# A change to a kernel

A Trainium2 kernel in Tile. Each change is traced through the code before it is run; then its result is given, and at the end why.

## The inputs

From the reference program:

~~~python
kernel_name = 'mk_adj_resnorm_d4_adj_64_1e2c82'
~~~

The reference program's inputs, by name, type and shape:

~~~text
x: float32 [16, 1024, 64]
adj: float32 [16, 1024, 1024]
nodemask: bool [16, 1024]
L0_gnn_W1: float32 [64, 128]
L0_gnn_b1: float32 [128]
L0_gnn_W2: float32 [128, 64]
L0_gnn_b2: float32 [64]
L1_gnn_W: float32 [3, 64, 64]
L1_gnn_b: float32 [3, 64]
L1_gnn_gamma: float32 [3, 64]
L1_gnn_beta: float32 [3, 64]
L2_gnn_W_neighbors: float32 [64, 64]
L2_gnn_W_self: float32 [64, 64]
L2_gnn_bias: float32 [1, 64]
~~~

## The kernel

This version passes the check below. Parts that the changes do not touch are left out, as marked.

~~~python
import itertools
from contextlib import ExitStack
import concourse.bass as bass
import concourse.tile as tile
from concourse import mybir
from concourse.bass import ds, ts
from concourse.masks import make_identity
from concourse._compat import with_exitstack
F32 = mybir.dt.float32
F16 = mybir.dt.float16
BF16 = mybir.dt.bfloat16
U8 = mybir.dt.uint8
U16 = mybir.dt.uint16
I32 = mybir.dt.int32
AF = mybir.ActivationFunctionType
ALU = mybir.AluOpType
AX = mybir.AxisListType
P = 128
T_THRESH = 10.0
MAGIC = 1.5 * 2.0**23
EPS = 1e-5
BIG = 2.0**60
TURN = 2
S = 6
NB, F = 64, 16
KC = 4
G8 = 8
@with_exitstack
def gnn_stack(
# ... lines 30 to 49 left out
):
    nc = tc.nc
    B, N, C = x.shape
    H = W1.shape[1]
    L = gW.shape[0]
    T = N // P
    HALF = N // 2
    V = nc.vector
    const = ctx.enter_context(tc.tile_pool(name="const", bufs=1))
    graph = ctx.enter_context(tc.tile_pool(name="graph", bufs=1))
    sorts = ctx.enter_context(tc.tile_pool(name="sorts", bufs=2))
    dil = ctx.enter_context(tc.tile_pool(name="dil", bufs=1))
    big = ctx.enter_context(tc.tile_pool(name="big", bufs=2))
    prod = ctx.enter_context(tc.tile_pool(name="prod", bufs=2))
    wts = ctx.enter_context(tc.tile_pool(name="wts", bufs=6))
    work = ctx.enter_context(tc.tile_pool(name="work", bufs=2))
    lay = ctx.enter_context(tc.tile_pool(name="lay", bufs=1))
    strm = ctx.enter_context(tc.tile_pool(name="strm", bufs=3))
    small = ctx.enter_context(tc.tile_pool(name="small", bufs=2))
    dram = ctx.enter_context(tc.tile_pool(name="dram", bufs=2, space=bass.MemoryType.DRAM))
    dram1 = ctx.enter_context(tc.tile_pool(name="dram1", bufs=1, space=bass.MemoryType.DRAM))
    ps_x = ctx.enter_context(tc.tile_pool(name="ps_x", bufs=3, space=bass.MemoryType.PSUM))
    ps_e = ctx.enter_context(tc.tile_pool(name="ps_e", bufs=3, space=bass.MemoryType.PSUM))
    ps_f = ctx.enter_context(tc.tile_pool(name="ps_f", bufs=1, space=bass.MemoryType.PSUM))
    ps_l = ctx.enter_context(tc.tile_pool(name="ps_l", bufs=1, space=bass.MemoryType.PSUM))
    def bank(pool, name, dt=F32):
        return pool.tile([P, 512 if dt == F32 else 1024], dt, tag="b", name=name)
    ident = const.tile([P, P], F32, name="ident")
    make_identity(nc, ident)
    ident16 = const.tile([P, P], F16, name="ident16")
    V.tensor_copy(ident16, ident)
    offdiag = const.tile([P, P], F16, name="offdiag")
    V.tensor_scalar(offdiag, ident, -1.0, 1.0, ALU.mult, ALU.add)
    one16 = const.tile([P, 2], F16, name="one16")
    V.memset(one16, 1.0)
    by_s = const.tile([P, 4, S], F32, name="by_s")
# ... lines 86 to 89 left out
    prows = []
    for i in range(2):
        t = const.tile([P, N], F16, name=f"prow{i}")
        nc.gpsimd.memset(t, 0.0)
        prows.append(t)
    mask8 = const.tile([P, B, T], U8, name="mask8")
    nc.sync.dma_start(out=mask8, in_=maskT)
    steps_in = [dram1.tile([TURN, P, C // 2, 2, 2, F], F16, name=f"steps{i}") for i in range(2)]
    rows_in = [dram1.tile([5, C, N], F16, name=f"rows{i}") for i in range(2 * TURN)]
    nosync = mybir.DependencyInfo(mybir.DependencyClass.NoSync, mybir.DependencyReason.DATA)
    before = {}
    def link(engine, ins):
        ins = getattr(ins, "ins", ins)
        if engine in before:
            tc.add_manual_dep(ins, before[engine].name, nosync, reason="in order")
        before[engine] = ins
    def transpose(out, in_, id_):
        link("PE", nc.tensor.transpose(out, in_, id_))
    def matmul(*args, **kw):
        link("PE", nc.tensor.matmul(*args, **kw))
# ... lines 110 to 113 left out
        def __init__(self, engine, name):
            self.engine, self.name = engine, name
        def __getattr__(self, op):
            call = getattr(self.engine, op)
            def do(*args, **kw):
                ins = call(*args, **kw)
                if Ordered.on:
                    link(self.name, ins)
                    if self.name == "DVE":
                        self.count(op, args[0])
                return ins
            return do
        def count(self, op, out):
            n = 1
            for d in out.shape[1:]:
                n *= d
            half = out.dtype in (F16, BF16)
            ns = dict(tensor_tensor_scan=2.1, scalar_tensor_tensor=1.05).get(op)
            if ns is None:
                ns = 0.53 if half else 1.05
                if op == "tensor_scalar":
                    ns /= 2
            Ordered.through = max(Ordered.through, Ordered.now) + 150 + ns * n
    V, A = Ordered(nc.vector, "DVE"), Ordered(nc.scalar, "ACT")
    waiting = []
    def later(*calls):
        item = list(calls)
        waiting.append(item)
        return item
    def finish(item):
        while item:
            item.pop(0)()
    def some_later():
        for item in waiting:
            if item:
                item.pop(0)()
        waiting[:] = [item for item in waiting if item]
    PE, PEV, PEN, PENV, HOLD, KEEP = "p", "pv", "pn", "pnv", "ph", "h"
    def pairs(a, k, j):
        v = a.rearrange("p (b s) -> p b s", s=2 * k)
        if j == k:
            return v[:, :, 0:k].unsqueeze(2), v[:, :, k : 2 * k].unsqueeze(2)
        v = v[:, :, j : 2 * k - j].rearrange("p b (g c s) -> p b g c s", c=2, s=j)
        return v[:, :, :, 0], v[:, :, :, 1]
    def ends(a, k, j):
        (ps, pn), (es, _) = a.ap
        return bass.AP(
            a.tensor, a.offset,
            [[ps, pn], [2 * k * es, N // (2 * k)], [(2 * k - j) * es, 2], [es, j]],
        )
    def kept_of(a, k, j):
        n = HALF if j == k else HALF // k * (k - j)
        return a[:, 0:n], a[:, 0:n].rearrange("p (b g s) -> p b g s", b=N // (2 * k), s=j)
    def slot(name):
        t = sorts.tile([P, 2 * N], F16, tag="s", name=name)
        return t.bitcast(F32), t[:, 0:N], t[:, N : 2 * N]
    def steps():
        k = 1
        while k < N:
            j = k
            while j:
                yield k, j
                j //= 2
            k *= 2
    swaps = [
        dram1.tile([P, HALF], F16, name=f"swaps{i}") for i, _ in enumerate(steps())
    ]
    def ranks_of(rows, alone):
        def extra(name):
            if not alone:
                return slot(name)
            t = strm.tile([P, N], F32, tag="a", name=name)
            h = t.bitcast(F16)
            return t, h[:, 0:N], h[:, N : 2 * N]
        ii = extra("ii")[0].bitcast(I32)
        nc.gpsimd.iota(ii, pattern=[[1, N]], base=0, channel_multiplier=0)
        _, r, d = slot("sr")
        V.tensor_copy(r, ii)
        spare = d
        for (k, j), kept in zip(reversed(list(steps())), reversed(swaps)):
            m = sorts.tile([P, HALF], F16, tag="m", name="m", bufs=2)
# ... lines 195 to 199 left out
            def kept_part(df=df, mf=mf):
                V.tensor_tensor(df, df, mf, ALU.mult)
            def both_sides(lo=lo, hi=hi, dv=dv):
                V.tensor_tensor(lo, lo, dv, ALU.add)
                V.tensor_tensor(hi, hi, dv, ALU.subtract)
            rest = later(kept_part, both_sides)
            yield
            finish(rest)
        def keep(y, a):
            for u in range(TURN):
                nc.sync.dma_start(out=rows[u][y], in_=a[u * C : (u + 1) * C, :])
        _, bj, f = extra("sb")
        V.tensor_scalar(bj, r, 1.0 / F, 1536.0 - 15.0 / 32.0, ALU.mult, ALU.add)
        V.tensor_scalar(bj, bj, -1536.0, None, ALU.add)
        keep(0, bj)
        V.tensor_scalar(f, bj, -float(F), None, ALU.mult)
        V.tensor_tensor(f, f, r, ALU.add)
        yield
        for y, cond, top in ((1, ALU.is_lt, 13.0), (3, ALU.is_ge, 23.0)):
            e, t = r, spare
            V.tensor_scalar(t, f, 10.0, 1024.0, cond, ALU.mult)
            V.tensor_scalar(e, f, -1.0, top, ALU.mult, ALU.add)
            V.tensor_tensor(e.bitcast(U16), e, t, ALU.mult)
            keep(y, e)
            if y == 1:
                V.tensor_tensor(t, e, bj, ALU.mult)
                keep(2, t)
            yield
    def sort_pair(b, rows, found, alone=False):
        v, _, _ = slot("sv")
        for u in range(TURN):
            for c2 in range(2):
                q0 = (u * 2 + c2) * (C // 2)
                nc.sync.dma_start(
# ... lines 234 to 236 left out
        for (k, j), kept in zip(steps(), swaps):
            v2, _, _ = slot("sv")
            m = sorts.tile([P, HALF], F16, tag="m", name="m", bufs=2)
# ... lines 240 to 256 left out
        t = small.tile([P, 6], F32, tag="span", name="span")
        bits = small.tile([P, 3], I32, tag="bits", name="bits")
# ... lines 259 to 269 left out
        scaled, _, _ = slot("sv")
# ... lines 271 to 273 left out
        back = dram.tile([P, 2], F32, name="back")
# ... lines 275 to 282 left out
        down, _, _ = slot("sv")
        V.tensor_copy(down[:, 0:F], scaled[:, 0:F])
        V.tensor_tensor(down[:, F:N], scaled[:, F:N], scaled[:, 0 : N - F], ALU.subtract)
        step, _, _ = slot("sv")
        V.tensor_tensor(step[:, 0 : N - 1], down[:, 0 : N - 1], down[:, 1:N], ALU.subtract)
        firsts, lasts = (a.rearrange("p (b f) -> p b f", f=F) for a in (down, step))
        V.tensor_scalar(lasts[:, :, F - 1 : F], firsts[:, :, 0:1], -1.0, None, ALU.mult)
        yield
        both = sorts.tile([P, 2 * N], F16, tag="s", name="sv")
# ... lines 292 to 304 left out
        if not alone:
            yield "4"
            yield from ranks_of(rows, False)
    def load_rows(rows, gr):
        for k in range(KC):
            nc.sync.dma_start(
                out=prows[gr % 2][32 * k : 32 * k + 10],
                in_=rows.rearrange("y (c q) n -> q y c n", c=2)[KC * gr + k],
            )
    def dilate(g, found):
        mk = small.tile([P, T], F32, tag="mk", name="mk")
        V.tensor_copy(mk, mask8[:, g, :])
        den = small.tile([P, 2, T], F32, tag="den", name="den", bufs=3)
        vt = graph.tile([P, T, N], F16, tag="vt", name="vt", bufs=2)
        def block_of(t):
            a = []
            for h in range(2):
                a.append(strm.tile([P, HALF], F32, tag="da", name="da", bufs=2))
                nc.sync.dma_start(out=a[h], in_=adj[g, ts(t, P), ts(h, HALF)])
            return a
        a = block_of(0)
        yield
        for t in range(T):
            sc = dil.tile([P, 2 * N], F16, tag="d", name="sc")
# ... lines 329 to 341 left out
            sk = small.tile([P, 5], F32, tag="sk", name="sk")
            G = nc.gpsimd
# ... lines 344 to 356 left out
            def edges(q=q, nb=nb):
                V.tensor_tensor(q, q, nb, ALU.mult)
            def own(q=q[:, ts(t, P)]):
                V.scalar_tensor_tensor(q, ident16, 0.25, q, ALU.mult, ALU.add)
            rest = later(edges, own)
# ... lines 362 to 384 left out
        rd = dram.tile([S, N], F16, name="rd")
        wd = dram.tile([S, N], F16, name="wd", bufs=3)
# ... lines 387 to 394 left out
        def wide_of(i):
            return by_s[:, i].unsqueeze(1).to_broadcast([P, T, S])
        pos = small.tile([P, T, S], F32, tag="pos", name="pos", bufs=1)
        nb1 = small.tile([P, T], F32, tag="nb1", name="nb1", bufs=1)
        rw = small.tile([P, T, 2 * S], F16, tag="rw", name="rw", bufs=1)
# ... lines 400 to 412 left out
        sc = dil.tile([P, 2 * N], F16, tag="d", name="sc")
# ... lines 414 to 416 left out
        found.append((vt, rd, wd, den))
    def mm(out, lhsT, rhs, start, stop, group=None):
        kw = {}
        if group is not None:
            kw = dict(tile_position=(0, 32 * group))
        matmul(out, lhsT=lhsT, rhs=rhs, start=start, stop=stop, skip_group_check=True, **kw)
    def quarters(a):
        return [(k, a[32 * k : 32 * k + 32]) for k in range(KC)]
    def word_part(gr, xw, k, part, alone=False):
        xi, t = part // 2, part % 2 * 4
        pa = bank(ps_x, "pa")
        for i in range(4):
            mm(
                pa[:, ts(i, P)], prows[gr % 2][:, ts(t + i, P)],
                words_by[:, k, xi * P : xi * P + P], True, True,
            )
        half = xw[:, xi, t : t + 4].rearrange("p t m -> p (t m)")
        if xi:
            A.activation(half, pa, AF.Abs)
        elif alone:
            V.tensor_scalar(half, pa, 0.0, 1.0, ALU.max, ALU.min)
        else:
            A.activation(half, pa, AF.Relu, bias=1.0, scale=-1.0)
    def word_end(xw, xi):
        whole = xw[:, xi].rearrange("p t m -> p (t m)")
        A.activation(whole, whole, AF.Relu, bias=1.0, scale=-1.0)
    def counts(vt, words, h, cc, dw):
        hs = ts(h, HALF)
        for k in range(KC):
            xw = words[k]
            x1 = bank(ps_x, "x1")
            for j in range(T):
                mm(x1, xw[:, 0, j], vt[:, j, hs], j == 0, j == T - 1)
                if j == T - 1:
                    A.activation(cc[:, k], x1, AF.Copy, bias=1024.0)
                yield
            x2 = bank(ps_x, "x2")
            for j in range(T):
                mm(x2, xw[:, 1, j], vt[:, j, hs], j == 0, j == T - 1)
                if j == T - 1:
                    A.activation(dw[:, 1, k], x2, AF.Copy)
                yield
                if j == 5:
                    mm(x1, neg16, cc[:, k], False, True)
                    A.activation(dw[:, 0, k], x1, AF.Copy, bias=1024.0)
                    yield
    class Unit:
        def __init__(self, gi, gr, h):
            self.gi, self.gr, self.h, self.hs = gi, gr, h, ts(h, HALF)
            self.mt, self.pr, self.q, self.pv, self.val = {}, {}, {}, {}, {}
            self.cc = big.tile([P, KC, HALF], F16, tag="cc", name="cc")
            self.dw = big.tile([P, 2, KC, HALF], F16, tag="dw", name="dw")
        def masks(self, s):
            mt = big.tile([P, KC, HALF], F16, tag="mt", name="mt", bufs=5)
            r = self.gi["rB"][s][:, self.hs]
            V.tensor_tensor(
                mt, self.cc, r.unsqueeze(1).to_broadcast([P, KC, HALF]), ALU.is_le
            )
            self.mt[s] = mt
        def products(self, s):
            mt = self.mt[s]
            pr = prod.tile([P, 2, KC * HALF], F16, tag="p", name="pr")
            V.tensor_tensor(
                pr,
                mt.rearrange("p k n -> p (k n)").unsqueeze(1).to_broadcast([P, 2, KC * HALF]),
                self.dw.rearrange("p a k n -> p a (k n)"), ALU.mult,
            )
            self.pr[s] = pr
        def words(self, s):
            pw, pr = bank(ps_e, "pw"), self.pr.pop(s)
            for k, o in quarters(pw):
                mm(o, subr[:, s, 32 * k : 32 * k + 32], rcs[self.gi["g"] % 2][:, self.hs], True, False, k)
            for a in range(2):
                for k, o in quarters(pw):
                    mm(o, red[:, a], pr[:, a, ts(k, HALF)], False, a == 1, k)
            q = work.tile([P, HALF], F16, tag="qq", name="qq")
            A.activation(q, pw, AF.Copy)
            self.q[s] = q
        def ranks(self, s):
            pv, q = bank(ps_e, "pv"), self.q.pop(s)
            for k, o in quarters(pv):
                mm(o, lead[:, 32 * k : 32 * k + 32], q, True, True, k)
            A.activation(pv, pv, AF.Relu, bias=thr, scale=BIG)
            self.pv[s] = pv
        def steps(self, s):
            pv, mt = self.pv.pop(s), self.mt.pop(s)
            for i in range(2):
                for k, o in quarters(pv):
                    mm(o, self.gi["txw"][:, KC * self.gr + k, i], mt[:, k], False, i == 1, k)
            val = work.tile([P, HALF], F32, tag="val", name="val", bufs=6)
            A.activation(val, pv, AF.Relu, scale=-1.0)
            return val
    def row_of(i):
        return 32 * (i % 4) + 8 * (i // 4)
    class Sums:
        def __init__(self, gi, gr):
            self.gi, self.gr, self.val = gi, gr, []
        def add(self, i):
            if i == 0:
                self.fc = bank(ps_f, "fc")
            f0 = 24 - 8 * i
            for j, val in enumerate(self.val):
                mm(self.fc[32 * j : 32 * j + 32], fin[:, f0 : f0 + 32], val, i == 0, i == 2, j)
            self.val = []
        def store(self):
            v = work.tile([P, HALF], F32, tag="sv", name="v", bufs=1)
            A.copy(v, self.fc)
            nc.sync.dma_start(out=self.gi["aggd"][self.gr], in_=v)
    def wide(name, tag=None, bufs=1):
        return lay.tile([P, HALF], F32, tag=tag or name, name=name, bufs=bufs)
    last_graph = []
    def stay_warm(n):
        for _ in range(n if last_graph else 0):
            matmul(
                bank(ps_x, "warm"), lhsT=ident16, rhs=rcs[0][:, 0:HALF], start=True, stop=True
            )
    def normalized(yT, name):
        yield PE
        pc = bank(ps_l, "pc")
        for t in range(T // 2):
            matmul(
                pc[:, ts(t, P)], lhsT=yT[:, ts(t, P)], rhs=center, start=True, stop=True
            )
        sq = wide("sq", tag="hw")
        A.activation(sq, pc, AF.Square)
        stay_warm(16)
        yield KEEP
        var = small.tile([P, T], F32, tag="var", name="var")
        V.tensor_reduce(var, sq.rearrange("p (t c) -> p t c", c=C), axis=AX.X, op=ALU.add)
        V.tensor_scalar(var, var, 1.0 / C, EPS, ALU.mult, ALU.add)
        rstd = small.tile([P, T], F32, tag="rstd", name="rstd")
        nc.gpsimd.tensor_tensor(rstd, var, neghalf, ALU.pow)
        yield KEEP
        dst = wide(name, tag="node")
        V.tensor_tensor(
            dst.rearrange("p (t c) -> p t c", c=C), pc.rearrange("p (t c) -> p t c", c=C),
            rstd.unsqueeze(2).to_broadcast([P, T, C]), ALU.mult,
        )
        return dst
    def turned(src):
        pt = bank(ps_l, "pt")
        for t in range(T // 2):
            transpose(pt[:, ts(t, P)], src[:, ts(t, P)], ident)
        return pt
    def block(src, j):
        o = (j % (T // 2)) * P + (j // (T // 2)) * C
        return src[:, o : o + C]
    def along(lhs, source, tiles=()):
        tiles = list(tiles)
        def fetch(n):
            for j in range(len(tiles), min(len(tiles) + n, T)):
                tiles.append(strm.tile([P, N], F32, tag="a", name="a"))
                nc.sync.dma_start(out=tiles[j], in_=source(j))
# ... lines 570 to 585 left out
    def flat(a):
        return a.rearrange("p h c -> p (h c)")
    def halves_in(dst, src):
        for h in range(2):
            nc.sync.dma_start(out=dst[h * C : (h + 1) * C], in_=src(h))
    def degrees(g, deg):
        def half_of(i):
            ac = strm.tile([P, HALF], F32, tag="ac", name="ac", bufs=1)
            j, h = divmod(i, 2)
            nc.sync.dma_start(out=ac, in_=adjT[g, ts(j, P), ts(h, HALF)])
            return ac
# ... lines 597 to 603 left out
    def held(g):
        tiles = []
        for i in range(6):
            t = wts.tile([P, 2, T, P], F16, tag="xw", name="xw").rearrange("p x t m -> p (x t m)")
            tiles.append(t.bitcast(F32))
        for i in range(2):
            t = big.tile([P, KC, HALF], F16, tag="cc", name="cc").rearrange("p k n -> p (k n)")
            tiles.append(t.bitcast(F32))
        for i in range(2):
            t = big.tile([P, 2, KC, HALF], F16, tag="dw", name="dw")
            t = t.rearrange("p a k n -> p (a k n)").bitcast(F32)
            tiles += [t[:, 0:N], t[:, N : 2 * N]]
        for i in range(2):
            t = prod.tile([P, 2, KC * HALF], F16, tag="p", name="pr")
# ... lines 618 to 624 left out
    def layers(g, aggd, wd, least, den, deg, rows=(), columns=()):
# ... lines 626 to 633 left out
        inv = dram.tile([2, N], F32, name="inv")
        x0 = wide("x0", tag="xa")
        halves_in(x0, lambda h: xT[g, :, ts(h, HALF)])
        mt = small.tile([P, HALF], U8, tag="mt", name="mt", bufs=1)
# ... lines 638 to 646 left out
        for i in range(S // 2):
            a = strm.tile([P, N], F32, tag="a", name="v").rearrange("p (s n) -> p s n", s=2)
# ... lines 649 to 654 left out
        byt = small.tile([3 * T, P], F32, tag="byt", name="byt", bufs=1)
# ... lines 656 to 681 left out
        py = bank(ps_l, "py")
# ... lines 683 to 692 left out
        x1 = wide("x1", tag="xa")
# ... lines 694 to 716 left out
        x2 = yield from normalized(y, "x2")
# ... lines 718 to 737 left out
        pa = yield from along(x3, lambda j: adjT[g, ts(j, P), :], columns)
# ... lines 739 to 749 left out
    def rows_of(g):
        return rows_in[g % (2 * TURN)]
    def sort_of(i, found, alone=False):
        rows = [rows_of(i * TURN + u) for u in range(TURN)]
        return sort_pair(i * TURN, rows, found, alone)
    def all_of(gen):
        for _ in gen:
            pass
    PLACE, BUSY, LATE = 2900, 4500, 4
    class Spread:
# ... lines 760 to 762 left out
        def __init__(self, gen, steps, first, end, wait=LATE):
            self.gen, self.steps, self.first, self.end, self.done = gen, steps, first, end, 0
            self.wait = wait
            self.next, self.held = "", 0
        def step(self, place):
            kind = self.next
            if "p" in kind:
# ... lines 770 to 780 left out
            if "v" in kind or ("h" in kind and "h" not in self.next):
                Spread.closed = place + 1
        def ready(self, place):
            if "h" in self.next:
                return place >= self.held + (2 if "p" in self.next else 1)
            if self.next[:1].isdigit() and place < self.held + int(self.next[0]):
                return False
            late = self.late(place)
            if late < 0 or (late < self.wait and Ordered.through - Ordered.now > BUSY):
                return False
            return "p" not in self.next or (
# ... lines 792 to 794 left out
            )
        def at(self, place):
            last = place + 1 >= self.end
            while self.gen is not None and (last or self.ready(place)):
                if "p" in self.next:
                    if Spread.taken and not last:
                        return
                    while Spread.owner not in (None, self):
                        Spread.owner.step(place)
                self.step(place)
        def late(self, place):
            if "h" in self.next:
                return self.end
            return place + 1 - self.first - (self.done + 1) * (self.end - self.first) / self.steps
    ROWS = 146
    SLOTS, n_sort = 2 * G8 * S, len(swaps)
    sorted_, parts, infos = [], [], {}
    def info(g):
        vt, rd, wd, den = parts.pop()
        infos[g] = dict(g=g, vt=vt, rd=rd, wd=wd, den=den, rB={})
        xs, back = sorted_[g // TURN]
        u = g % TURN
        least = small.tile([P, 2], F32, tag="least", name="least", bufs=3)
        for h in range(2):
            nc.sync.dma_start(out=least[h * C : (h + 1) * C], in_=back[u * C : (u + 1) * C])
        txw = graph.tile([P, C // 2, 2, 2, F], F16, tag="txw", name="txw", bufs=2)
        nc.sync.dma_start(
            out=txw.rearrange("p q i c f -> p (q i c f)"),
            in_=xs[u].rearrange("p q i c f -> p (q i c f)"),
        )
        nc.sync.dma_start(out=rcs[g % 2][0:S], in_=rd)
        infos[g].update(least=least, txw=txw)
    def units():
        for g in range(B):
            for gr in range(G8):
                for h in range(2):
                    yield g, gr, h
    all_units = list(units())
    n_units = len(all_units)
    def load_rank(g, s):
        r = graph.tile([P, N], F16, tag=f"rB{s}", name="rB")
        nc.sync.dma_start(out=r, in_=infos[g]["rd"][s].partition_broadcast(P))
        infos[g]["rB"][s] = r
    sorting, dilating = sort_of(0, sorted_, True), dilate(0, parts)
    Ordered.on = True
    for i, what in enumerate(sorting):
        if i == 0:
            onerow = strm.tile([P, N], F32, tag="a", name="onerow").bitcast(F16)[0:C, 0:N]
            nc.gpsimd.memset(onerow, 1.0)
            for r in rows_in:
                nc.sync.dma_start(out=r[4], in_=onerow)
            nothing = strm.tile([P, N], F32, tag="a", name="nothing").bitcast(F16)
            nc.gpsimd.memset(nothing, 0.0)
            for r in steps_in:
                for u in range(TURN):
# ... lines 850 to 856 left out
    all_of(dilating)
    Ordered.on, Ordered.through = False, 0
    neg16 = const.tile([P, P], F16, name="neg16")
    V.tensor_scalar(neg16, ident, -1.0, None, ALU.mult)
    ones = const.tile([P, P], F32, name="ones")
    nc.gpsimd.memset(ones, 1.0)
    neghalf = const.tile([P, T], F32, name="neghalf")
    nc.gpsimd.memset(neghalf, -0.5)
    icol = const.tile([P, 8], I32, name="icol")
    col = const.tile([P, 32], F32, name="col")
    def column(i):
        return col[:, i : i + 1]
    nc.gpsimd.iota(icol[:, 0:1], pattern=[[0, 1]], base=0, channel_multiplier=1)
# ... lines 870 to 872 left out
    PCOL, PHALF, PBLK = column(0), column(1), column(2)
    PODD, PF = column(3), column(4)
    V.scalar_tensor_tensor(PODD, PHALF, -2.0, PCOL, ALU.mult, ALU.add)
    V.scalar_tensor_tensor(PF, PBLK, -16.0, PCOL, ALU.mult, ALU.add)
    PEVEN = column(5)
    V.tensor_scalar(PEVEN, PODD, -1.0, 1.0, ALU.mult, ALU.add)
    def iota16(t, pattern):
        i = strm.tile([P, N], I32, tag="a", name="ioti")
        nc.gpsimd.iota(i[:, 0:P], pattern=pattern, base=0, channel_multiplier=0)
        V.tensor_copy(t, i[:, 0:P])
        return t
    setup = strm.tile([P, N], F32, tag="a", name="setup").bitcast(F16)
    iota_bb = iota16(setup[:, 0:P], [[1, NB], [0, 2]]).rearrange("p (b c) -> p b c", c=2)
    iota_f = iota16(setup[:, P : 2 * P], [[0, P // F], [1, F]])
    iota_c = iota16(setup[:, 2 * P : 3 * P], [[1, P // F], [0, F]])
    iota_w = iota16(setup[:, 3 * P : 4 * P], [[1, P]])
    lead = const.tile([P, P], F16, name="lead")
    sgn = column(7)
    V.tensor_scalar(sgn, PF, 9.0, 2.0, ALU.is_equal, ALU.mult)
    V.tensor_scalar(sgn, sgn, -1.0, None, ALU.add)
    lt = setup[:, 4 * P : 5 * P]
# ... lines 894 to 905 left out
    red = const.tile([P, 2, 32], F16, name="red")
# ... lines 907 to 911 left out
    subr = const.tile([P, S, P], F16, name="subr")
    fin = const.tile([P, 56], F32, name="fin")
# ... lines 914 to 939 left out
    qparts = const.tile([P, 3], F32, name="qparts")
# ... lines 941 to 943 left out
    by_row = strm.tile([P, N], F32, tag="a", name="by_row")[:, 0 : S * P]
# ... lines 945 to 954 left out
    rcs = []
    for i in range(2):
        t = const.tile([P, N], F16, name=f"ranks{i}")
# ... lines 958 to 961 left out
    scales = const.tile([P, 32], F32, name="scales")
# ... lines 963 to 967 left out
    base16 = const.tile([P, 1], F16, name="base16")
# ... lines 969 to 975 left out
    words_of = setup[:, 5 * P : 7 * P].rearrange("p (x b c) -> p x b c", x=2, c=2)
    pi = column(26)
    V.scalar_tensor_tensor(pi, column(8), -32.0, PCOL, ALU.mult, ALU.add)
    pw_ = const.tile([P, 8], F32, name="pw_")
    for y in range(5):
        V.tensor_scalar(pw_[:, 6:7], pi, 2.0 * y, None, ALU.is_equal)
        V.tensor_scalar(
            pw_[:, y : y + 1], pi, 2.0 * y + 1.0, pw_[:, 6:7], ALU.is_equal, ALU.add
        )
    slope, level = column(27), column(28)
    V.scalar_tensor_tensor(slope, pw_[:, 1:2], -2.0, pw_[:, 4:5], ALU.mult, ALU.add)
    V.scalar_tensor_tensor(level, pw_[:, 2:3], 2.0, pw_[:, 1:2], ALU.mult, ALU.add)
    V.tensor_tensor(level, level, pw_[:, 0:1], ALU.subtract)
    V.tensor_scalar(words_of[:, 0], iota_bb, slope, level, ALU.mult, ALU.add)
    V.tensor_scalar(slope, pw_[:, 4:5], -1.0, None, ALU.mult)
    V.tensor_tensor(level, pw_[:, 0:1], pw_[:, 4:5], ALU.add)
    V.tensor_tensor(level, level, pw_[:, 3:4], ALU.subtract)
    V.tensor_scalar(words_of[:, 1], iota_bb, slope, level, ALU.mult, ALU.add)
    for c2, mine in enumerate((PEVEN, PODD)):
        V.tensor_scalar(words_of[:, :, :, c2], words_of[:, :, :, c2], mine, None, ALU.mult)
    words_by = const.tile([P, KC, 2 * P], F16, name="words_by")
    nc.gpsimd.memset(words_by, 0.0)
    for k in range(KC):
        r = slice(32 * k, 32 * k + 32)
        V.tensor_copy(words_by[r, k], words_of[r].rearrange("p x b c -> p (x b c)"))
    load_rows(rows_of(0), 0)
    load_rows(rows_of(0), 1)
    words = {0: {}}
    for k in range(KC):
        words[0][k] = wts.tile([P, 2, T, P], F16, tag="xw", name="xw")
        for part in range(4):
            word_part(0, words[0][k], k, part, True)
        word_end(words[0][k], 1)
    all_of(sorting)
    info(0)
    for s in range(S):
        load_rank(0, s)
    def words_at(place):
        nq, at = divmod(place + 6, 4 * S)
        nq += 1
        k, j = divmod(at, 6)
        if nq >= B * G8:
            return
        if j == 0:
            words.setdefault(nq, {})[k] = wts.tile([P, 2, T, P], F16, tag="xw", name="xw")
        xi, j = divmod(j, 3)
        if j < 2:
            word_part(nq, words[nq][k], k, 2 * xi + j)
        else:
            word_end(words[nq][k], xi)
    live = {}
    def unit_of(u):
        g, gr, h = all_units[u]
        live[u] = Unit(infos[g], gr, h)
        return live[u], counts(infos[g]["vt"], words[g * G8 + gr], h, live[u].cc, live[u].dw)
    _, counting = unit_of(0)
    all_of(counting)
    live[0].masks(0)
    w1 = const.tile([P, 2, H], F32, name="w1")
    gw = const.tile([P, L, 2, C], F32, name="gw")
    wn = const.tile([P, 2, C], F32, name="wn")
    ws = const.tile([P, 2, C], F32, name="ws")
# ... lines 1038 to 1045 left out
    w2 = const.tile([H, C], F32, name="w2")
    nc.sync.dma_start(out=w2, in_=W2)
    vcol = const.tile([P, 3 + 3 * L], F32, name="vcol")
# ... lines 1049 to 1057 left out
    def vec(i):
        return vcol[:, i : i + 1]
    center = const.tile([P, P], F32, name="center")
# ... lines 1061 to 1064 left out
    for place in range(-6, 0):
        words_at(place)
    _, counting = unit_of(1)
    all_of(itertools.islice(counting, 68 // S))
    pairs_of, background, resident = {}, [], ()
    for y in range(n_units * S + S + 2):
        Ordered.on = y < n_units * S
        u, i = divmod(y, S)
        g, z = divmod(y, SLOTS)
        running = u < n_units
        if running and z == 0:
            infos[g]["aggd"] = dram.tile([G8, P, HALF], F32, name="aggd")
            deg = small.tile([P, 3, T], F32, tag="deg", name="deg")
            base = 2 * SLOTS * g
            if g == 0 and TURN < B:
                background.append(
                    Spread(sort_of(1, sorted_), 2 * n_sort + 12, 0, base + 2 * SLOTS + ROWS)
                )
            if g + 1 < B:
                background.append(Spread(dilate(g + 1, parts), 64, base, base + 168))
            background.append(
                Spread(degrees(g, deg), 2 * T + 2, base, base + 184)
# ... lines 1087 to 1107 left out
        q, p = divmod(y, 2 * S)
        nq = q + 1
        if running and p == 2 and nq + 1 < B * G8:
            load_rows(rows_of((nq + 1) // G8), (nq + 1) % G8)
        nu, sixth = divmod(y + 1, S)
        nu += 1
        if sixth == 0 and nu < n_units:
            _, counting = unit_of(nu)
        v, s = divmod(y + 1, S)
        if v < n_units:
            live[v].masks(s)
            some_later()
        v, s = divmod(y, S)
# ... lines 1121 to 1123 left out
        for half in range(2):
            if running:
# ... lines 1126 to 1128 left out
                if g % TURN and place == base + ROWS and g + 3 < B:
                    background.append(
                        Spread(
                            sort_of((g + 3) // TURN, sorted_), 2 * n_sort + 12, place,
                            place + 4 * SLOTS,
                        )
                    )
# ... lines 1136 to 1140 left out
            if running:
                words_at(2 * y + half)
            if nu < n_units:
                n = 2 * sixth + half
                all_of(itertools.islice(counting, 68 * (n + 1) // 12 - 68 * n // 12))
        if nu < n_units and sixth == S - 1:
            all_of(counting)
        if z >= SLOTS - S + 2 and g + 1 < B:
            load_rank(g + 1, z - (SLOTS - S + 2))
        if z < 2 and 0 < g < B:
            load_rank(g, S - 2 + z)
        if z == 1 and g == B:
# ... lines 1153 to 1161 left out
def program(shapes):
# ... lines 1163 to 1167 left out
    for name, (shape, dtype) in shapes.items():
        kind = "ExternalOutput" if name == "out" else "ExternalInput"
        dt = mybir.dt.from_np(dtype)
        args.append(nc.dram_tensor(f"{name}_dram", shape, dt, kind=kind).ap())
# ... lines 1172 to 1177 left out
    b, n, _ = x.shape
# ... lines 1179 to 1192 left out
def kernel(**inputs):
    from concourse.bass_utils import run_bass_kernel_spmd
    given = arrays_of(inputs)
    shapes = {name: (a.shape, a.dtype) for name, a in given.items()}
    shapes["out"] = shapes["x"]
    nc = program(shapes)
    r = run_bass_kernel_spmd(nc, [{f"{k}_dram": a for k, a in given.items()}], core_ids=[0])
    return r.results[0]["out_dram"]
~~~

## The check

Each version is built for the chip and then run in the instruction-level simulator with its race detector on. The run must end, and the outputs must be finite and agree with the reference within bounds. A version can fail by a data race, a semaphore race, a deadlock, NaN or inf, wrong values, a read of memory that it has not written, or a refusal by the build. The simulator fills memory that was never written with NaN and refuses most reads of bytes that still belong to an earlier tile. Tile gives a tile its slot at its first write; tiles of one tag take their slots in the order in which the code first writes them, while other ready work may be reordered; a deadlock over slots is found when the kernel is built.

## Change 1, to the kernel above

~~~diff
--- before.py
+++ after.py
@@ -1,4 +1,3 @@
-import itertools
 from contextlib import ExitStack
 import concourse.bass as bass
 import concourse.tile as tile
@@ -20,6 +19,10 @@
 MAGIC = 1.5 * 2.0**23
 EPS = 1e-5
 BIG = 2.0**60
+UNIT = 16.0 + 2.0**-3
+FULL = 8192.0
+COUNTED = 1024.0 + (FULL - 8.0) / UNIT
+HIGH = 16.0 + 2.0**-6
 TURN = 2
 S = 6
 NB, F = 64, 16
@@ -74,6 +77,10 @@
     ps_l = ctx.enter_context(tc.tile_pool(name="ps_l", bufs=1, space=bass.MemoryType.PSUM))
     def bank(pool, name, dt=F32):
         return pool.tile([P, 512 if dt == F32 else 1024], dt, tag="b", name=name)
+    def sums_bank(name):
+        return ps_x.tile([P, 512], F32, tag="x", name=name, bufs=2)
+    def side_bank(name):
+        return ps_x.tile([P, 512], F32, tag="y", name=name, bufs=1)
     ident = const.tile([P, P], F32, name="ident")
     make_identity(nc, ident)
     ident16 = const.tile([P, P], F16, name="ident16")
@@ -95,7 +102,7 @@
     mask8 = const.tile([P, B, T], U8, name="mask8")
     nc.sync.dma_start(out=mask8, in_=maskT)
     steps_in = [dram1.tile([TURN, P, C // 2, 2, 2, F], F16, name=f"steps{i}") for i in range(2)]
-    rows_in = [dram1.tile([5, C, N], F16, name=f"rows{i}") for i in range(2 * TURN)]
+    rows_in = [dram1.tile([3, C, N], F16, name=f"rows{i}") for i in range(2 * TURN)]
     nosync = mybir.DependencyInfo(mybir.DependencyClass.NoSync, mybir.DependencyReason.DATA)
     before = {}
     def link(engine, ins):
@@ -215,16 +222,12 @@
         V.tensor_scalar(f, bj, -float(F), None, ALU.mult)
         V.tensor_tensor(f, f, r, ALU.add)
         yield
-        for y, cond, top in ((1, ALU.is_lt, 13.0), (3, ALU.is_ge, 23.0)):
-            e, t = r, spare
-            V.tensor_scalar(t, f, 10.0, 1024.0, cond, ALU.mult)
-            V.tensor_scalar(e, f, -1.0, top, ALU.mult, ALU.add)
-            V.tensor_tensor(e.bitcast(U16), e, t, ALU.mult)
-            keep(y, e)
-            if y == 1:
-                V.tensor_tensor(t, e, bj, ALU.mult)
-                keep(2, t)
-            yield
+        e, t = r, spare
+        V.tensor_scalar(t, f, 15.0, 1024.0, ALU.is_lt, ALU.mult)
+        V.tensor_scalar(e, f, -1.0, 18.0, ALU.mult, ALU.add)
+        V.tensor_tensor(e.bitcast(U16), e, t, ALU.mult)
+        keep(1, e)
+        yield
     def sort_pair(b, rows, found, alone=False):
         v, _, _ = slot("sv")
         for u in range(TURN):
@@ -308,7 +311,7 @@
     def load_rows(rows, gr):
         for k in range(KC):
             nc.sync.dma_start(
-                out=prows[gr % 2][32 * k : 32 * k + 10],
+                out=prows[gr % 2][32 * k : 32 * k + 6],
                 in_=rows.rearrange("y (c q) n -> q y c n", c=2)[KC * gr + k],
             )
     def dilate(g, found):
@@ -423,43 +426,55 @@
     def quarters(a):
         return [(k, a[32 * k : 32 * k + 32]) for k in range(KC)]
     def word_part(gr, xw, k, part, alone=False):
-        xi, t = part // 2, part % 2 * 4
-        pa = bank(ps_x, "pa")
+        t = part * 4
+        pa = side_bank("pa")
         for i in range(4):
-            mm(
-                pa[:, ts(i, P)], prows[gr % 2][:, ts(t + i, P)],
-                words_by[:, k, xi * P : xi * P + P], True, True,
-            )
-        half = xw[:, xi, t : t + 4].rearrange("p t m -> p (t m)")
-        if xi:
-            A.activation(half, pa, AF.Abs)
-        elif alone:
-            V.tensor_scalar(half, pa, 0.0, 1.0, ALU.max, ALU.min)
+            mm(pa[:, ts(i, P)], prows[gr % 2][:, ts(t + i, P)], words_by[:, k], True, True)
+        half = xw[:, t : t + 4].rearrange("p t m -> p (t m)")
+        if alone:
+            V.tensor_scalar(half, pa, 0.0, UNIT, ALU.max, ALU.min)
         else:
-            A.activation(half, pa, AF.Relu, bias=1.0, scale=-1.0)
-    def word_end(xw, xi):
-        whole = xw[:, xi].rearrange("p t m -> p (t m)")
-        A.activation(whole, whole, AF.Relu, bias=1.0, scale=-1.0)
-    def counts(vt, words, h, cc, dw):
-        hs = ts(h, HALF)
+            A.activation(pa, pa, AF.Relu, bias=UNITS, scale=-1.0)
+            A.activation(half, pa, AF.Relu, bias=UNITS, scale=-1.0)
+    chain = []
+    def parts_of(x, unit, k):
+        tmp = {}
+        def bins():
+            mm(x, uncount, unit.cc[:, k], False, True)
+            tmp["h"] = work.tile([P, HALF], F16, tag="h16", name="h16", bufs=2)
+            A.activation(tmp["h"], x, AF.Copy, bias=HIGH - 2.0**-7 + 2.0**-12)
+        def high():
+            mm(x, neg16, tmp["h"], False, True)
+            tmp["l"] = work.tile([P, HALF], F16, tag="l16", name="l16", bufs=2)
+            A.activation(tmp["l"], x, AF.Copy, bias=32.0 * HIGH, scale=32.0)
+            y0 = side_bank("y0")
+            mm(y0, diff_h, tmp["h"], True, True)
+            A.activation(unit.dw[:, 0, k], y0, AF.Identity, bias=FIRST)
+        def low():
+            y1 = side_bank("y1")
+            mm(y1, diff_c, unit.cc[:, k], True, False)
+            mm(y1, diff_l, tmp["l"], False, True)
+            A.activation(unit.dw[:, 1, k], y1, AF.Copy)
+        return bins, high, low
+    def counts(unit, words):
+        vt, rc = unit.gi["vt"], rcs[unit.gi["g"] % 2]
         for k in range(KC):
-            xw = words[k]
-            x1 = bank(ps_x, "x1")
-            for j in range(T):
-                mm(x1, xw[:, 0, j], vt[:, j, hs], j == 0, j == T - 1)
-                if j == T - 1:
-                    A.activation(cc[:, k], x1, AF.Copy, bias=1024.0)
+            x = sums_bank("x")
+            for phase in range(3):
+                for n in range(3 * phase, 3 * phase + 3):
+                    if n == 0:
+                        mm(x, offset, rc[:, unit.hs], True, False)
+                    else:
+                        mm(x, words[k][:, n - 1], vt[:, n - 1, unit.hs], False, n == T)
+                if phase == 2:
+                    A.activation(
+                        unit.cc[:, k], x, AF.Copy, bias=COUNTED, scale=1.0 / UNIT
+                    )
+                if chain:
+                    chain.pop(0)()
+                if phase == 2:
+                    chain.extend(parts_of(x, unit, k))
                 yield
-            x2 = bank(ps_x, "x2")
-            for j in range(T):
-                mm(x2, xw[:, 1, j], vt[:, j, hs], j == 0, j == T - 1)
-                if j == T - 1:
-                    A.activation(dw[:, 1, k], x2, AF.Copy)
-                yield
-                if j == 5:
-                    mm(x1, neg16, cc[:, k], False, True)
-                    A.activation(dw[:, 0, k], x1, AF.Copy, bias=1024.0)
-                    yield
     class Unit:
         def __init__(self, gi, gr, h):
             self.gi, self.gr, self.h, self.hs = gi, gr, h, ts(h, HALF)
@@ -528,7 +543,7 @@
     def stay_warm(n):
         for _ in range(n if last_graph else 0):
             matmul(
-                bank(ps_x, "warm"), lhsT=ident16, rhs=rcs[0][:, 0:HALF], start=True, stop=True
+                side_bank("warm"), lhsT=ident16, rhs=rcs[0][:, 0:HALF], start=True, stop=True
             )
     def normalized(yT, name):
         yield PE
@@ -842,7 +857,7 @@
             onerow = strm.tile([P, N], F32, tag="a", name="onerow").bitcast(F16)[0:C, 0:N]
             nc.gpsimd.memset(onerow, 1.0)
             for r in rows_in:
-                nc.sync.dma_start(out=r[4], in_=onerow)
+                nc.sync.dma_start(out=r[2], in_=onerow)
             nothing = strm.tile([P, N], F32, tag="a", name="nothing").bitcast(F16)
             nc.gpsimd.memset(nothing, 0.0)
             for r in steps_in:
@@ -858,6 +873,17 @@
     Ordered.on, Ordered.through = False, 0
     neg16 = const.tile([P, P], F16, name="neg16")
     V.tensor_scalar(neg16, ident, -1.0, None, ALU.mult)
+    diff_l = const.tile([P, P], F16, name="diff_l")
+    V.tensor_copy(diff_l[:, 0:2], ident[:, 0:2])
+    V.tensor_tensor(diff_l[:, 2:P], ident[:, 2:P], ident[:, 0 : P - 2], ALU.subtract)
+    diff_h = const.tile([P, P], F16, name="diff_h")
+    V.tensor_scalar(diff_h, diff_l, 2.0**-5, None, ALU.mult)
+    diff_c = const.tile([P, P], F16, name="diff_c")
+    V.tensor_copy(diff_c, diff_l)
+    V.memset(diff_c[:, 0:2], 0.0)
+    offset = const.tile([P, P], F16, name="offset")
+    nc.gpsimd.memset(offset, 0.0)
+    nc.gpsimd.memset(offset[32:33], -FULL / 1024.0)
     ones = const.tile([P, P], F32, name="ones")
     nc.gpsimd.memset(ones, 1.0)
     neghalf = const.tile([P, T], F32, name="neghalf")
@@ -886,6 +912,14 @@
     iota_f = iota16(setup[:, P : 2 * P], [[0, P // F], [1, F]])
     iota_c = iota16(setup[:, 2 * P : 3 * P], [[1, P // F], [0, F]])
     iota_w = iota16(setup[:, 3 * P : 4 * P], [[1, P]])
+    uncount = const.tile([P, P], F16, name="uncount")
+    firsts = setup[:, 4 * P : 5 * P]
+    V.tensor_copy(firsts, iota16(setup[:, 5 * P : 6 * P], [[0, NB], [1, 2]]))
+    V.tensor_scalar(firsts, firsts, PCOL, UNIT + FULL / 1024.0, ALU.is_equal, ALU.mult)
+    V.scalar_tensor_tensor(uncount, ident, -UNIT, firsts, ALU.mult, ALU.add)
+    FIRST, UNITS = column(18), column(19)
+    V.tensor_scalar(FIRST, PCOL, 2.0, -HIGH / 32.0, ALU.is_lt, ALU.mult)
+    nc.gpsimd.memset(UNITS, UNIT)
     lead = const.tile([P, P], F16, name="lead")
     sgn = column(7)
     V.tensor_scalar(sgn, PF, 9.0, 2.0, ALU.is_equal, ALU.mult)
@@ -973,63 +1007,56 @@
     V.tensor_scalar(thr, last, 1.0e6, 0.5, ALU.mult, ALU.add)
     V.tensor_tensor(thr, thr, pb[:, 0:1], ALU.add)
     V.tensor_scalar(thr, thr, -BIG, None, ALU.mult)
-    words_of = setup[:, 5 * P : 7 * P].rearrange("p (x b c) -> p x b c", x=2, c=2)
+    words_of = setup[:, 5 * P : 6 * P].rearrange("p (b c) -> p b c", c=2)
     pi = column(26)
     V.scalar_tensor_tensor(pi, column(8), -32.0, PCOL, ALU.mult, ALU.add)
     pw_ = const.tile([P, 8], F32, name="pw_")
-    for y in range(5):
+    for y in range(3):
         V.tensor_scalar(pw_[:, 6:7], pi, 2.0 * y, None, ALU.is_equal)
         V.tensor_scalar(
             pw_[:, y : y + 1], pi, 2.0 * y + 1.0, pw_[:, 6:7], ALU.is_equal, ALU.add
         )
     slope, level = column(27), column(28)
-    V.scalar_tensor_tensor(slope, pw_[:, 1:2], -2.0, pw_[:, 4:5], ALU.mult, ALU.add)
-    V.scalar_tensor_tensor(level, pw_[:, 2:3], 2.0, pw_[:, 1:2], ALU.mult, ALU.add)
-    V.tensor_tensor(level, level, pw_[:, 0:1], ALU.subtract)
-    V.tensor_scalar(words_of[:, 0], iota_bb, slope, level, ALU.mult, ALU.add)
-    V.tensor_scalar(slope, pw_[:, 4:5], -1.0, None, ALU.mult)
-    V.tensor_tensor(level, pw_[:, 0:1], pw_[:, 4:5], ALU.add)
-    V.tensor_tensor(level, level, pw_[:, 3:4], ALU.subtract)
-    V.tensor_scalar(words_of[:, 1], iota_bb, slope, level, ALU.mult, ALU.add)
+    V.tensor_scalar(slope, pw_[:, 2:3], 32.0, None, ALU.mult)
+    V.scalar_tensor_tensor(level, pw_[:, 0:1], -32.0, pw_[:, 1:2], ALU.mult, ALU.add)
+    V.tensor_scalar(words_of, iota_bb, slope, level, ALU.mult, ALU.add)
     for c2, mine in enumerate((PEVEN, PODD)):
-        V.tensor_scalar(words_of[:, :, :, c2], words_of[:, :, :, c2], mine, None, ALU.mult)
-    words_by = const.tile([P, KC, 2 * P], F16, name="words_by")
+        V.tensor_scalar(words_of[:, :, c2], words_of[:, :, c2], mine, None, ALU.mult)
+    words_by = const.tile([P, KC, P], F16, name="words_by")
     nc.gpsimd.memset(words_by, 0.0)
     for k in range(KC):
         r = slice(32 * k, 32 * k + 32)
-        V.tensor_copy(words_by[r, k], words_of[r].rearrange("p x b c -> p (x b c)"))
+        V.tensor_copy(words_by[r, k], words_of[r].rearrange("p b c -> p (b c)"))
     load_rows(rows_of(0), 0)
     load_rows(rows_of(0), 1)
-    words = {0: {}}
+    words = {}
+    def words_for(nq, k):
+        w = words.setdefault(nq, {})
+        if k % 2 == 0:
+            both = wts.tile([P, 2, T, P], F16, tag="xw", name="xw")
+            w[k], w[k + 1] = both[:, 0], both[:, 1]
+        return w[k]
     for k in range(KC):
-        words[0][k] = wts.tile([P, 2, T, P], F16, tag="xw", name="xw")
-        for part in range(4):
-            word_part(0, words[0][k], k, part, True)
-        word_end(words[0][k], 1)
+        for part in range(2):
+            word_part(0, words_for(0, k) if not part else words[0][k], k, part, not part)
     all_of(sorting)
     info(0)
     for s in range(S):
         load_rank(0, s)
     def words_at(place):
-        nq, at = divmod(place + 6, 4 * S)
+        nq, at = divmod(place + 7, 4 * S)
         nq += 1
         k, j = divmod(at, 6)
-        if nq >= B * G8:
+        if nq >= B * G8 or j % 3:
             return
-        if j == 0:
-            words.setdefault(nq, {})[k] = wts.tile([P, 2, T, P], F16, tag="xw", name="xw")
-        xi, j = divmod(j, 3)
-        if j < 2:
-            word_part(nq, words[nq][k], k, 2 * xi + j)
-        else:
-            word_end(words[nq][k], xi)
+        w = words[nq][k] if j else words_for(nq, k)
+        word_part(nq, w, k, j // 3)
     live = {}
     def unit_of(u):
         g, gr, h = all_units[u]
         live[u] = Unit(infos[g], gr, h)
-        return live[u], counts(infos[g]["vt"], words[g * G8 + gr], h, live[u].cc, live[u].dw)
-    _, counting = unit_of(0)
-    all_of(counting)
+        return counts(live[u], words[g * G8 + gr])
+    all_of(unit_of(0))
     live[0].masks(0)
     w1 = const.tile([P, 2, H], F32, name="w1")
     gw = const.tile([P, L, 2, C], F32, name="gw")
@@ -1062,10 +1089,11 @@
     for h in range(2):
         b_ = center[h * C : (h + 1) * C, h * C : (h + 1) * C]
         V.tensor_scalar(b_, b_, -1.0 / C, None, ALU.add)
-    for place in range(-6, 0):
+    for place in range(-7, 0):
         words_at(place)
-    _, counting = unit_of(1)
-    all_of(itertools.islice(counting, 68 // S))
+    counting = unit_of(1)
+    for _ in range(4):
+        next(counting)
     pairs_of, background, resident = {}, [], ()
     for y in range(n_units * S + S + 2):
         Ordered.on = y < n_units * S
@@ -1078,7 +1106,7 @@
             base = 2 * SLOTS * g
             if g == 0 and TURN < B:
                 background.append(
-                    Spread(sort_of(1, sorted_), 2 * n_sort + 12, 0, base + 2 * SLOTS + ROWS)
+                    Spread(sort_of(1, sorted_), 2 * n_sort + 11, 0, base + 2 * SLOTS + ROWS)
                 )
             if g + 1 < B:
                 background.append(Spread(dilate(g + 1, parts), 64, base, base + 168))
@@ -1109,10 +1137,10 @@
         nq = q + 1
         if running and p == 2 and nq + 1 < B * G8:
             load_rows(rows_of((nq + 1) // G8), (nq + 1) % G8)
-        nu, sixth = divmod(y + 1, S)
+        nu, sixth = divmod(y + 2, S)
         nu += 1
         if sixth == 0 and nu < n_units:
-            _, counting = unit_of(nu)
+            counting = unit_of(nu)
         v, s = divmod(y + 1, S)
         if v < n_units:
             live[v].masks(s)
@@ -1129,7 +1157,7 @@
                 if g % TURN and place == base + ROWS and g + 3 < B:
                     background.append(
                         Spread(
-                            sort_of((g + 3) // TURN, sorted_), 2 * n_sort + 12, place,
+                            sort_of((g + 3) // TURN, sorted_), 2 * n_sort + 11, place,
                             place + 4 * SLOTS,
                         )
                     )
@@ -1141,10 +1169,9 @@
             if running:
                 words_at(2 * y + half)
             if nu < n_units:
-                n = 2 * sixth + half
-                all_of(itertools.islice(counting, 68 * (n + 1) // 12 - 68 * n // 12))
-        if nu < n_units and sixth == S - 1:
-            all_of(counting)
+                next(counting)
+            elif chain:
+                chain.pop(0)()
         if z >= SLOTS - S + 2 and g + 1 < B:
             load_rank(g + 1, z - (SLOTS - S + 2))
         if z < 2 and 0 < g < B:
~~~

### Trace

1. Hunks in order.
   - Constants: `UNIT` 16.125, `FULL` 8192, `COUNTED` 1024 + 8184/16.125, `HIGH` 16.015625.
   - `ps_x` banks become tag `x` (2) and tag `y` (1).
   - `rows_in` goes from 5 rows to 3, and `ranks_of` keeps rows 0 and 1.
   - `load_rows` fills 6 partitions per group.
   - `word_part` writes one word per bin. `counts` derives `cc`, and `parts_of` derives `dw[0]` and `dw[1]` through `chain`, with new tags `h16` and `l16`.
   - `stay_warm` uses the `y` bank, and the ones row moves to index 2.
   - New constants: `diff_l`, `diff_h`, `diff_c`, `offset`, `uncount`, `FIRST`, `UNITS`.
   - `words_by` halves, and two words share one `xw` tile.
   - `words_at`, `unit_of` and the loop start earlier, and the sort step count becomes `2 * n_sort + 11`.

2. PSUM space. `ps_x` holds 2+1 banks, `ps_e` 3, `ps_f` 1 and `ps_l` 1, which is 8 of 8. Each tile is 2 KiB. No printed `bank(ps_x, ...)` remains.

3. Can the single `y` bank deadlock? `pa`, `y0`, `y1` and `warm` are each written by matmuls and drained by the ACT or DVE reader traced directly after, before the next one is written. `x` has two slots. The sum for k+1 opens at phase 0, just before `bins` for k, and `high` is the last user of the old `x` at phase 1. The third sum opens after that. No cycle appears.

4. Do the prows rows match? `keep(0)` is bj, `keep(1)` is e and row 2 is ones. The `"q y c n"` order gives partitions 2y+q, 6 in all. `pw_` selects y=0..2. Partitions 6 to 31 of each group were memset to 0 and meet zero weights. This closes on `nc.gpsimd.memset(t, 0.0)`.

5. Is `dw` complete before it is read?
   - `all_of(unit_of(0))` leaves three calls for k=3. The first three `next(counting)` calls of unit 1 pop `bins`, `high` and `low`, so unit 0 is complete before y=0. The fourth call pops unit 1's first `bins`.
   - At y=0, `divmod(2,6)` gives unit 1. Two trips per y bring it to 12 at y=3.
   - Unit 2 starts at y=4 and pops unit 1's last calls at places 8, 9 and 10. `masks(0)` for unit 1 comes at y=5, when `cc` has been complete since y=3.
   - Unit 2's first `cc` write is at y=5, after unit 0's `masks(5)` at y=4. Two `cc` slots suffice.
   - At the end, `elif chain` drains the last three. The exact place of `products` is in left-out lines.

6. Are words ready? For nq=1, `words_at` runs k=0 at places -7 and -4, k=1 at -1 and 2, k=2 at 5 and 8, and k=3 at 11 and 14. Unit 2 reads k=0..3 from places 8, 11, 14 and 17. An even k creates the pair and an odd k finds its half. Rows for nq=3 overwrite `prows[1]` at y=14, after nq=1 ended at y=7. At the graph change, unit 16 is now made at y=88 and needs `infos[1]`. The call to `info` is left out, while the dilation's end is base+168, or y=83.

7. What number does a word carry? e has bits (18-f)·1024, so it is 2^(3-f) for f<15: 8, 4, 2, ... and 0 for f=15. `words_of` gives pa = 32(b-bj)+e, clamped to 0..16.125. Bins below b give 16.125, the same bin gives e and later bins give 0. So the sum is 16.125n + y with y in [0,16), less 8·1024 if rcs row 32 holds 1024. That row is filled in left-out lines, but `-FULL / 1024.0` states the intent.

8. Is the offset precise enough? The magnitude starts at 8192 and moves toward 0, where fp32 spacing is at most 2^-11, the smallest e. Only sums past +8192 are coarser. Closed for ordinary counts.

9. Does `cc` round to an integer? `cc = x/UNIT + COUNTED` is 1024 + n + (y-8)/16.125. For n ≥ 1 it is above 1024, fp16 spacing is 1 and the error of at most 0.496 rounds away. For n=0 and y<8 it is below 1024, where fp16 spacing is 0.5. With y=0 it is 1023.504, which rounds to 1023.5. Up to y of about 3.97 the result is 1023.5. The old code had `bias=1024.0` with no centring by -8.

10. Is that half harmless? In `masks`, `is_le` against a rank at or above 1024 decides the same. In `bins` it is not cancelled: `uncount` is -16.125 on the diagonal and 24.125 from row 0 or 1 into every column of that channel. The constant must be 24.125·1024 = 24704 to remove 16512 and 8192. Rows 0 and 1 are bin 0, where n=0 on every trip, so they sit in the affected range. With neither f=0 nor f=1 of bin 0 a neighbour, y0<4 and the supply is 24.125·1023.5, short by 12.0625.

11. Does anything downstream undo it?
   - For n≥1, x after `bins` is y-12.0625 instead of y. `h` is x+HIGH rounded, and `l` is 32(x-h+HIGH), so both follow the shifted x.
   - `diff_h` takes differences m against m-2, and the masked sum telescopes to (h_M-HIGH)/32 through `FIRST`. The shift stays, at about -0.377.
   - For bin 0 itself, x is y-8192+8·1023.5, that is y-4.
   - `diff_c` telescopes to cc_M-cc_0 = n+0.5.
   - The shifted h falls below 16, where fp16 spacing is finer than 2^-6, so the split at f=9/10 is also lost.

12. Could the two errors cancel in `red`? Its lines are left out. The printed data are bits 2^(-2-f) in `dw[0]`, 2^(8-f) in `dw[1]`, and a count. One fixed pair (-0.377, +0.5) would have to vanish for every f after rounding in `q`. Nothing printed arranges that.

13. How often is it met? It occurs for any node that lacks both of the two lowest-ranked values of a channel as neighbours. With 64 bins of 16 and ordinary adjacency, that covers many nodes. The wrong values stay finite, and `lead` with `thr` then picks another element.

14. Engines and memory. `offset[32:33]` starts on a quadrant, GpSimd writes only SBUF, and ScalarE rewrites `pa` as F32, legal for PSUM. `FIRST` and `UNITS` use columns 18 and 19, and whether a left-out line reuses them is not visible. `lt` reuses `firsts` after `uncount` has read it, which Tile orders.

15. Weighing. Ordering, slots and banks close. The first fault expected is numeric: `cc` for an empty prefix lands on 1023.5 while `uncount` assumes 1024, so selected elements should be wrong but finite. The remaining doubt is in the unseen fill of rcs and in `red`.

Verdict before the run: it gives wrong values (chance of passing: 27 in 100).

### Result

The version passed the check.

## Why change 1 passed

A near version read memory that it had not written, or went out of bounds:

~~~text
RuntimeError: Attempt to read data for sbuf tensor dw_1752 (id: 286) accessed memory that's partially uninitialized
~~~

From that version to this one:

~~~diff
--- before.py
+++ after.py
@@ -473,6 +473,7 @@
                 if chain:
                     chain.pop(0)()
+                if phase == 2:
+                    chain.extend(parts_of(x, unit, k))
                 yield
-            chain.extend(parts_of(x, unit, k))
     class Unit:
         def __init__(self, gi, gr, h):
~~~

The sensitive place is the hand-off between `counts` generators. `for k in range(KC)` with `for phase in range(3)` yields 12 times. Unit 1 gets four `next(counting)` before the loop and two per `y` for y=0 to 3: exactly 12. At y=4 `counting = unit_of(nu)` replaces the generator, so nothing after its twelfth `yield` ever runs.

In this version `chain.extend(parts_of(x, unit, k))` stands before that `yield`, under `if phase == 2`. The k=3 calls `bins`, `high` and `low` are therefore queued on the twelfth call. Unit 2's first three calls pop them at places 8, 9 and 10, which writes `unit.dw[:, 0, k]` and `unit.dw[:, 1, k]` for k=3.

The near version queued them after the `yield`. Its k=3 extension needed a thirteenth resume; unit 0 had it through `all_of(unit_of(0))`, unit 1 did not. A quarter of that `dw` stayed unwritten while `products` reads the whole tile, which fits "partially uninitialized" for `dw_1752`. That this is unit 1's tile is likely; the message does not name the unit.

The rule comes from the code (a replaced generator never runs its tail) and from the checker's message.

On a chip. No chip run of this version is shown, and a pass in the simulator leaves that open.

The trace in hindsight. Steps 9 to 13 went wrong as a forecast. Step 9's 1023.5 and step 10's 12.0625 follow from the printed formulas if row 32 of `rcs` is 1024 and `vt` is 0 or 1. Step 13 then asserted "that covers many nodes" with no figure for neighbour density, and step 15 made that the verdict. The printed lines give neither the density nor the decoding in `red`. They do show `V.scalar_tensor_tensor(q, ident16, 0.25, q, ALU.mult, ALU.add)`, which the trace never weighed before treating every entry as 0 or 1. The pass shows no excess error on the test's inputs; whether the case arises at all, or is absorbed, is not settled, and a sparser input was not run. The passing version has the same lines.

Step 5's counts recount correctly, 4+8=12 and places 8, 9 and 10. It did not say that they depend on the extension standing before the last `yield`, which is the place that could most easily break.

Two smaller statements of the trace are false, without effect on the outcome. Step 3 says that an ACT or DVE reader drains `warm`; `stay_warm` issues only a matmul, and nothing printed reads that tile, so its release waits for the matmul alone. Step 4 writes the partition as 2y+q; `[KC * gr + k]` fixes q, and the partition is 2y+c, still 6 in all.

To carry over. When a generator is advanced a fixed number of times and then replaced, count its yields and check that the work queued for its last item stands before the final `yield`. A numeric fault that needs a certain input density should not carry the verdict unless the printed code gives that density.
